# Graph network on Laplacian eigenvectors with layer norm and skip LSTMs

A Trainium2 kernel in raw Bass, and a series of changes to it. Each change is traced through the code, then its result is given.

The kernel reduces a 128 by 128 graph Laplacian to tridiagonal form in 126 Householder steps, which the tensor, vector and scalar engines share through PSUM banks 0 to 3. It brackets the eigenvalues by counting negative pivots at many shifts, builds eigenvectors, and corrects them in three refinement rounds. Two graph layers then run over eight groups of four chunks, using banks 0 to 3 and 4 to 7 in turn, and LSTMs with skips 1 to 4 follow. Each engine runs its own instruction stream, and counting semaphores order them, including the vector engine against its own earlier instructions. Some semaphores get an advance increment, so that the first waits on a fresh buffer pass.

## The inputs

The reference program's inputs, by name, type and shape:

~~~text
x: float32 [128, 128, 128]
adj: float32 [128, 128]
L0_gnn_W1: float32 [128, 128]
L0_gnn_b1: float32 [128]
L0_gnn_W2: float32 [128, 128]
L0_gnn_b2: float32 [128]
L1_gnn_Wg0: float32 [128, 128]
L1_gnn_bg0: float32 [128]
L1_gnn_Wg1: float32 [128, 128]
L1_gnn_bg1: float32 [128]
L1_gnn_Wih: float32 [4, 512, 128]
L1_gnn_Whh: float32 [4, 512, 128]
L1_gnn_bih: float32 [4, 512]
L1_gnn_bhh: float32 [4, 512]
~~~

## The kernel

This version passes the check below. Parts that the changes do not touch are left out, as marked.

~~~python
from contextlib import ExitStack
import concourse.bass as bass
from concourse import mybir
F32 = mybir.dt.float32
ALU = mybir.AluOpType
ACT = mybir.ActivationFunctionType
AX_X = mybir.AxisListType.X
N = 128
NB = 128
CB = 4
CW = CB * N
GROUP = 4
GROUPS = NB // (CB * GROUP)
SKIPS = 4
GATES = 4
EPS = 1e-5
LOAD_PARTS = 8
STEPS = N - 2
LN_PER_STEP = 2
PLAIN_STEPS = STEPS - NB // LN_PER_STEP
SHIFTS = 24
LOCAL_PASSES = 2
PASSES = 1 + LOCAL_PASSES
HALF = N // 2
REFINEMENTS = 3
CLOSE = 2e-6
DEFLATED = 3.4e-7
BIG = 1e18
TINY = 1e-30
GATE_BLOCK = (0, 2, 1, 3)
GATE_FUNC = (ACT.Sigmoid, ACT.Tanh, ACT.Sigmoid, ACT.Sigmoid)
I_, G_, F_, O_ = range(4)
LSTM_BATCHES = {1: 4, 2: 8, 3: 8, 4: 16}
def gates_of(step):
    return [I_, G_, F_, O_] if step > 0 else [I_, G_, O_]
def lstm_plan():
    plan, units, gates, prods = {}, 0, 0, 0
    for p in range(1, SKIPS + 1):
        iters = NB // LSTM_BATCHES[p] // 2
        per_gates = 2 * sum(len(gates_of(s)) for s in range(p))
        per_prods = 2 * (p - 1)
        plan[p] = dict(iters=iters, units0=units, gates0=gates, prods0=prods,
                       units=2 * p, gates=per_gates, prods=per_prods)
        units += iters * 2 * p
        gates += iters * per_gates
        prods += iters * per_prods
    return plan, units
PLAN, UNITS = lstm_plan()
def unit_offsets(stream, step):
    gates = sum(2 * len(gates_of(s)) for s in range(step)) + stream * len(gates_of(step))
    prods = 2 * (step - 1) + stream if step > 0 else 0
    return 2 * step + stream, gates, prods
def build_program(nc, x, adj, W1, b1, W2, b2, Wg0, bg0, Wg1, bg1, Wih, Whh, bih, bhh, out):
    with ExitStack() as ctx:
        def sb(name, shape):
            return ctx.enter_context(nc.sbuf_tensor(name, shape, F32))
        def sem(name):
            return ctx.enter_context(nc.semaphore(name))
        X = sb("X", [N, NB * N])
        H = sb("H", [N, NB * N])
# ... lines 61 to 66 left out
        U = sb("U", [N, N])
        U_T = sb("U_T", [N, N])
# ... lines 69 to 76 left out
        ln_stats = sb("ln_stats", [N, 6 * NB])
        ln_mean2, ln_var = sb("ln_mean2", [N, NB]), sb("ln_var", [N, NB])
        ln_scale, ln_shift = sb("ln_scale", [N, NB]), sb("ln_shift", [N, NB])
        small = sb("small", [N, 32])
        sign_tmp = sb("sign_tmp", [N, 64])
        const_cols = sb("const_cols", [N, 4])
        tiny_col, eps_col, row_index = (const_cols[:, i:i + 1] for i in range(3))
        shift_index = sb("shift_index", [N, SHIFTS])
        col_index = sb("col_index", [N, N])
        work = sb("work", [N, 12 * CW])
        taken = [0]
        def tile(width=N):
            taken[0] += width
            assert taken[0] <= 12 * CW
            return work[:, taken[0] - width:taken[0]]
# ... lines 92 to 98 left out
        Y, Y_T, LU, E = tile(), tile(), tile(), tile()
        pivots_v = pivots.rearrange("p (k s) -> p k s", s=SHIFTS)
        def slot(i):
            return work[:, i * CW:(i + 1) * CW]
# ... lines 103 to 108 left out
        Xv = X[:, :].rearrange("p (b d) -> p b d", d=N)
        Hv = H[:, :].rearrange("p (b d) -> p b d", d=N)
        staged_weights = H[:, 0:2 * SKIPS * GATES * N].rearrange("p (m c) -> p m c", c=N)
        N_BLOCKS = 2 * SKIPS * GATES
        bank = [ctx.enter_context(nc.psum_tensor(f"bank{i}", [N, 512], F32)) for i in range(8)]
        p_x, p_row, p_prod, p_q = (bank[i][:, 0:N] for i in range(4))
        p_norm2 = bank[2][:, N:N + 1]
        small_loaded, weights_loaded, x_loaded = sem("small_loaded"), sem("weights_loaded"), sem("x_loaded")
        stored, consts = sem("stored"), sem("consts")
        degree_psum, degree_ready, degree_root = sem("degree_psum"), sem("degree_ready"), sem("degree_root")
        inv_root_ready, inv_root_row = sem("inv_root_ready"), sem("inv_root_row")
        half_lap_ready, half_lap_T = sem("half_lap_ready"), sem("half_lap_T")
        setup_pe, setup_dve = sem("setup_pe"), sem("setup_dve")
        blocks_turned, blocks_copied = sem("blocks_turned"), sem("blocks_copied")
        dve_step = sem("dve_step")
        a_ready, x_col_ready, x_diag_ready, x_row_ready = sem("a_ready"), sem("x_col_ready"), sem("x_diag_ready"), sem("x_row_ready")
        e_next_ready, next_row_psum, next_row_ready = sem("e_next_ready"), sem("next_row_psum"), sem("next_row_ready")
        prod_ready, norm_ready, v_ready, tv_ready = sem("prod_ready"), sem("norm_ready"), sem("v_ready"), sem("tv_ready")
        bv_ready, vq_ready, q_ready = sem("bv_ready"), sem("vq_ready"), sem("q_ready")
        ln_var_ready, ln_std_ready, ln_scales, ln1_done = sem("ln_var_ready"), sem("ln_std_ready"), sem("ln_scales"), sem("ln1_done")
        alpha_ready, index_sum_ready, index_ready = sem("alpha_ready"), sem("index_sum_ready"), sem("index_ready")
        tri_ready, tri_rows = sem("tri_ready"), sem("tri_rows")
        fwd_pivot, bwd_pivot, fwd_recip, bwd_recip = sem("fwd_pivot"), sem("bwd_pivot"), sem("fwd_recip"), sem("bwd_recip")
        fwd_nonzero, bwd_nonzero = sem("fwd_nonzero"), sem("bwd_nonzero")
        y_norm2, y_norm, y_ready, y_turned, y_copied = sem("y_norm2"), sem("y_norm"), sem("y_ready"), sem("y_turned"), sem("y_copied")
        qy_psum, u_ready, ut_ready = sem("qy_psum"), sem("u_ready"), sem("ut_ready")
        lu_psum, lu_ready, gram_psum, rayleigh_psum = sem("lu_psum"), sem("lu_ready"), sem("gram_psum"), sem("rayleigh_psum")
# ... lines 136 to 140 left out
        stats_ready = sem("stats_ready")
        z_psum, z_ready, g0_psum, g0_biased, g0_ready = sem("z_psum"), sem("z_ready"), sem("g0_psum"), sem("g0_biased"), sem("g0_ready")
        g1_psum, g1_ready, mix_psum, state_ready = sem("g1_psum"), sem("g1_ready"), sem("mix_psum"), sem("state_ready")
        gate_psum, gate_ready, c_ready, tanh_ready = sem("gate_psum"), sem("gate_ready"), sem("c_ready"), sem("tanh_ready")
        h_ready, cell_prod = sem("h_ready"), sem("cell_prod")
        h_copied, h_turned, result_ready = sem("h_copied"), sem("h_turned"), sem("result_ready")
        GATES_AHEAD, H_AHEAD, STATES_AHEAD, X1_AHEAD = 8, 2, GROUP, GROUP
        def rows4(a):
            return a.rearrange("p (b d) -> p b d", d=N)
        def windows(p, b0, step):
            return Hv[:, bass.ds(b0, LSTM_BATCHES[p]), step:step + p * (N // p - 1) + 1:p]
        def unit(t, p):
            nb, nw = LSTM_BATCHES[p], N // p
            return t[:, 0:nb * nw].rearrange("p (b w) -> p b w", w=nw)
        block = ctx.enter_context(nc.Block())
        @block.sync
        def _(sp):
# ... lines 158 to 170 left out
            with sp.Fori(0, NB // CB) as c:
                sp.wait_ge(result_ready, c + 1)
                sp.dma_start(out[bass.ds(c * CB, CB)].rearrange("b n d -> n b d"),
                             Xv[:, bass.ds(c * CB, CB), :]).then_inc(stored, 16)
            sp.wait_ge(stored, 16 * (NB // CB))
        WEIGHT_LOADS = 16 * 12
        @block.gpsimd
        def _(gp):
# ... lines 179 to 181 left out
            pool.memset(eps_col, EPS).then_inc(consts, 1)
            pool.memset(ident[:, :], 0.0).then_inc(consts, 1)
            pool.memset(below[:, :], 1.0).then_inc(consts, 1)
            pool.iota(shift_index[:, :], [[1, SHIFTS]], base=1, channel_multiplier=0,
                      allow_small_or_imprecise_dtypes=True).then_inc(consts, 1)
# ... lines 187 to 199 left out
            with gp.Fori(1, GROUPS) as g:
                for j in range(GROUP):
                    gp.wait_ge(agg_psum, g * GROUP + (j + 1 - GROUP))
                    pool.tensor_copy(ln_slot[j], H[:, bass.ds(g * (GROUP * CW) + j * CW, CW)]).then_inc(ln_slot_ready, 1)
            gp.wait_ge(h_ready, UNITS + H_AHEAD)
            for j in range(2):
                pool.tensor_copy(ln_slot[j], H[:, j * CW:(j + 1) * CW]).then_inc(h_copied, 1)
            with gp.Fori(1, NB // CB // 2) as c:
                for j in range(2):
                    gp.wait_ge(h_turned, c * 2 + (j - 1))
                    pool.tensor_copy(ln_slot[j], H[:, bass.ds(c * (2 * CW) + j * CW, CW)]).then_inc(h_copied, 1)
        @block.scalar
        def _(act):
            A_ = nc.scalar
            act.wait_ge(degree_ready, 1)
            A_.activation(small[:, 4:5], small[:, 3:4], ACT.Sqrt).then_inc(degree_root, 1)
            act.wait_ge(consts, 10)
            A_.copy(e_next, ident[:, 1:2]).then_inc(e_next_ready, 1)
            with act.Fori(0, STEPS) as k:
                act.wait_ge(prod_ready, k + 1)
                A_.activation(small[:, 10:11], p_norm2, ACT.Sqrt, bias=tiny_col).then_inc(norm_ready, 1)
                act.wait_ge(alpha_ready, k + 1)
                A_.copy(next_row, p_row).then_inc(next_row_ready, 1)
                A_.copy(e_next, ident[:, bass.ds(k + 2, 1)]).then_inc(e_next_ready, 1)
            def ln_std():
                A_.activation(ln_var[:, :], ln_var[:, :], ACT.Sqrt, bias=eps_col, scale=1.0 / N).then_inc(ln_std_ready, 1)
            act.wait_ge(ln_var_ready, 1)
            ln_std()
            for m in range(N_BLOCKS // 4):
                act.wait_ge(blocks_turned, 4 * (m + 1))
                A_.copy(gate_weights[:, m * 512:(m + 1) * 512], bank[4 + m % 4][:, :]).then_inc(blocks_copied, 1)
            act.wait_ge(ln_scales, 2)
            with act.Fori(0, NB) as b:
                A_.activation(H[:, bass.ds(b * N, N)], X[:, bass.ds(b * N, N)], ACT.Relu,
                              bias=ln_shift[:, bass.ds(b, 1)], scale=ln_scale[:, bass.ds(b, 1)]).then_inc(ln1_done, 1)
            act.wait_ge(y_norm2, 1)
            A_.activation(small[:, 31:32], small[:, 30:31], ACT.Sqrt).then_inc(y_norm, 1)
            A_.copy(sign_tmp[:, 63:64], small[:, 30:31]).then_inc(gate_ready, GATES_AHEAD)
            A_.copy(sign_tmp[:, 62:63], small[:, 30:31]).then_inc(state_ready, STATES_AHEAD)
            A_.copy(sign_tmp[:, 61:62], small[:, 30:31]).then_inc(x1_ready, X1_AHEAD)
            act.wait_ge(vectors_ready, 1)
            with act.Fori(0, GROUPS) as g:
                for j in range(GROUP):
                    act.wait_ge(agg_psum, g * GROUP + (j + 1))
                    A_.copy(slot_a[j], bank[j][:, :]).then_inc(agg_ready, 1)
                for j in range(GROUP):
                    act.wait_ge(hidden_psum, g * GROUP + (j + 1))
                    A_.activation(slot_b[j], bank[4 + j][:, :], ACT.Relu, bias=b1_col).then_inc(hidden_ready, 1)
            act.wait_ge(ln_var_ready, 2)
            ln_std()
            act.wait_ge(ln_scales, 4)
            def normalise(g, j):
                for b in range(CB):
                    at = g * (GROUP * CB) + (j * CB + b)
                    last = A_.activation(ln_slot[j][:, b * N:(b + 1) * N], X[:, bass.ds(at * N, N)], ACT.Relu,
                                         bias=ln_shift[:, bass.ds(at, 1)], scale=ln_scale[:, bass.ds(at, 1)])
                last.then_inc(ln2_ready, 1)
            def second_layer(g, more):
                for j in range(GROUP):
                    act.wait_ge(g0_biased, g * GROUP + (j + 1))
                    A_.activation(slot_b[j], slot_b[j], ACT.Relu).then_inc(g0_ready, 1)
                if more:
                    for j in range(GROUP):
                        act.wait_ge(z_psum, g * GROUP + (j + 1))
                        normalise(g + 1, j)
                for j in range(GROUP):
                    act.wait_ge(mix_psum, g * GROUP + (j + 1))
                    A_.activation(H[:, bass.ds(g * (GROUP * CW) + j * CW, CW)], bank[4 + j][:, :], ACT.Relu).then_inc(state_ready, 1)
            for j in range(GROUP):
                normalise(0, j)
# ... lines 270 to 272 left out
            for p in range(1, SKIPS + 1):
                L = PLAN[p]
                with act.Fori(0, L['iters']) as it:
                    def gates(a, s):
                        u, g, _ = unit_offsets(a, s)
                        act.wait_ge(h_ready, it * L['units'] + (L['units0'] + u - 1 + H_AHEAD))
                        for n, gi in enumerate(gates_of(s)):
                            act.wait_ge(gate_psum, it * L['gates'] + (L['gates0'] + g + n + 1))
                            c = (p - 1) * GATES + GATE_BLOCK[gi]
                            A_.activation(unit(gate_slot[a][gi], p), unit(bank[4 * a + gi], p), GATE_FUNC[gi],
                                          bias=bias_cols[:, c:c + 1]).then_inc(gate_ready, 1)
                    def tanh_c(a, s):
                        u, _, _ = unit_offsets(a, s)
                        act.wait_ge(c_ready, it * L['units'] + (L['units0'] + u + 1))
                        A_.activation(unit(gate_slot[a][G_], p), unit(c_slot[a], p), ACT.Tanh).then_inc(tanh_ready, 1)
                    if p == 1:
                        gates(0, 0)
# ... lines 290 to 298 left out
        def _(pe):
            T = nc.tensor
            def mm(dst, lhsT, rhs, **kw):
                return T.matmul(dst, lhsT, rhs, start=kw.get("start", True), stop=kw.get("stop", True))
            pe.wait_ge(small_loaded, 16)
            pe.wait_ge(consts, 10)
            mm(bank[0][:, 0:1], adj_s[:, :], ones[:, 0:1]).then_inc(degree_psum, 1)
            pe.wait_ge(inv_root_ready, 1)
            mm(p_row, small[:, 6:7].to_broadcast([N, N]), ident[:, 0:N]).then_inc(inv_root_row, 1)
            pe.wait_ge(half_lap_ready, 1)
            T.transpose(p_x, B, ident[:, 0:N]).then_inc(half_lap_T, 1)
            with pe.Fori(0, STEPS) as k:
                pe.wait_ge(e_next_ready, k + 1)
                pe.wait_ge(a_ready, k + 1)
                mm(p_row, e_next.to_broadcast([N, N]), A).then_inc(next_row_psum, 1)
                pe.wait_ge(x_col_ready, k + 1)
                mm(bank[2][:, 0:N + 1], x_col.to_broadcast([N, N]), AX).then_inc(prod_ready, 1)
                pe.wait_ge(x_diag_ready, k + 1)
                mm(p_x, ones[:, :], x_diag).then_inc(x_row_ready, 1)
                pe.wait_ge(v_ready, k + 1)
                pe.wait_ge(q_ready, k + 1)
                mm(p_q, small[:, 14:15].to_broadcast([N, N]), Q_T).then_inc(vq_ready, 1)
            pe.wait_ge(tri_ready, 2)
            mm(p_x, ones[:, :], x_diag).then_inc(tri_rows, 1)
            mm(p_row, ones[:, :], Z).then_inc(tri_rows, 1)
            pe.wait_ge(setup_dve, 1)
            T.transpose(bank[4][:, 0:20], bias_rows[:, :], ident[0:20, 0:20]).then_inc(setup_pe, 1)
            T.transpose(bank[5][:, 0:N], adj_s[:, :], ident[:, 0:N]).then_inc(setup_pe, 1)
            pe.wait_ge(setup_dve, 2)
            mm(bank[6][:, 0:N], b2_col.to_broadcast([N, N]), ident[:, 0:N]).then_inc(setup_pe, 1)
            mm(bank[7][:, 0:N], bg1_col.to_broadcast([N, N]), ident[:, 0:N]).then_inc(setup_pe, 1)
            pe.wait_ge(setup_dve, 3)
            mm(bank[4][:, 0:N], ones[:, :], adj_T[:, :]).then_inc(setup_pe, 1)
            pe.wait_ge(setup_dve, 6)
            for m in range(N_BLOCKS):
                if m >= 16:
                    pe.wait_ge(blocks_copied, m // 4 - 3)
                T.transpose(bank[4 + m // 4 % 4][:, (m % 4) * N:(m % 4 + 1) * N], staged_weights[:, m, :],
                            ident[:, 0:N]).then_inc(blocks_turned, 1)
            pe.wait_ge(index_sum_ready, 1)
            mm(bank[2][:, 0:1], B, ones[:, 0:1]).then_inc(index_ready, 1)
            pe.wait_ge(y_ready, 1)
            T.transpose(p_x, Y_T, ident[:, 0:N]).then_inc(y_turned, 1)
            pe.wait_ge(y_copied, 1)
            mm(p_row, Q_T, Y).then_inc(qy_psum, 1)
            mm(p_prod, Y, Q_T).then_inc(qy_psum, 1)
            with pe.Fori(0, REFINEMENTS) as r:
                pe.wait_ge(u_ready, r + 1)
                pe.wait_ge(ut_ready, r + 1)
                mm(p_row, lap, U[:, :]).then_inc(lu_psum, 1)
                mm(p_x, U[:, :], U[:, :]).then_inc(gram_psum, 1)
                pe.wait_ge(lu_ready, r + 1)
                mm(p_prod, U[:, :], LU).then_inc(rayleigh_psum, 1)
                pe.wait_ge(lam_ready, r + 1)
                mm(p_q, small[:, 3:4].to_broadcast([N, N]), ident[:, 0:N]).then_inc(lam_row, 1)
                pe.wait_ge(e_ready, r + 1)
                mm(p_x, U_T[:, :], E).then_inc(correction_psum, 1)
                mm(p_row, E, U_T[:, :]).then_inc(correction_psum, 1)
            pe.wait_ge(signed_ready, 1)
            T.transpose(p_x, U_T[:, :], ident[:, 0:N]).then_inc(signed_turned, 1)
            def per_batch(dst, src, rhs):
                for b in range(CB):
                    last = mm(dst[:, b * N:(b + 1) * N], src[:, b * N:(b + 1) * N], rhs)
                return last
            pe.wait_ge(vectors_ready, 1)
            with pe.Fori(0, GROUPS) as g:
                def nth(j):
                    return g * GROUP + (j + 1)
                for j in range(GROUP):
                    pe.wait_ge(ln_slot_ready, nth(j))
                    per_batch(bank[j], ln_slot[j], U[:, :]).then_inc(agg_psum, 1)
                for j in range(GROUP):
                    pe.wait_ge(agg_ready, nth(j))
                    pe.wait_ge(x1_ready, g * GROUP + (j + 1 - GROUP + X1_AHEAD))
                    mm(bank[4 + j][:, :], w1[:, :], slot_a[j]).then_inc(hidden_psum, 1)
                for j in range(GROUP):
                    pe.wait_ge(hidden_ready, nth(j))
                    per_batch(bank[j], slot_b[j], w2[:, :]).then_inc(mlp_psum, 1)
                for j in range(GROUP):
                    pe.wait_ge(mlp_ready, nth(j))
                    mm(bank[4 + j][:, :], U_T[:, :], slot_a[j]).then_inc(back_psum, 1)
            with pe.Fori(0, GROUPS) as g:
                def nth(j):
                    return g * GROUP + (j + 1)
# ... lines 383 to 385 left out
                for j in range(GROUP):
                    pe.wait_ge(z_ready, nth(j))
                    pe.wait_ge(state_ready, g * GROUP + (j + 1 - GROUP + STATES_AHEAD))
                    mm(bank[4 + j][:, :], wg0[:, :], slot_a[j]).then_inc(g0_psum, 1)
                for j in range(GROUP):
                    pe.wait_ge(g0_ready, nth(j))
                    per_batch(bank[j], slot_b[j], wg1[:, :]).then_inc(g1_psum, 1)
                for j in range(GROUP):
                    pe.wait_ge(g1_ready, nth(j))
                    per_batch(bank[4 + j], slot_a[j], adj_T[:, :]).then_inc(mix_psum, 1)
            pe.wait_ge(state_ready, GROUPS * GROUP + STATES_AHEAD)
            for p in range(1, SKIPS + 1):
                L, nb = PLAN[p], LSTM_BATCHES[p]
                pe.wait_ge(h_ready, L['units0'] + H_AHEAD)
                with pe.Fori(0, L['iters']) as it:
                    for s in range(p):
                        for a in range(2):
                            u, g, _ = unit_offsets(a, s)
                            if s > 0:
                                pe.wait_ge(h_ready, it * L['units'] + (L['units0'] + u - 1 + H_AHEAD))
                            else:
                                behind = len(gates_of(p - 1)) if a == 0 else 0
                                pe.wait_ge(gate_ready, it * L['gates'] + (L['gates0'] + GATES_AHEAD - behind))
                            for gi in gates_of(s):
                                m = (p - 1) * GATES + GATE_BLOCK[gi]
# ... lines 411 to 417 left out
            def turn_back(j, copied, read):
                pe.wait_ge(h_copied, copied)
                if read is not None:
                    pe.wait_ge(result_ready, read)
                for b in range(CB):
                    last = mm(bank[j][:, b * N:(b + 1) * N], ln_slot[j][:, b * N:(b + 1) * N], ident[:, 0:N])
                last.then_inc(h_turned, 1)
# ... lines 425 to 431 left out
        def _(dve):
            V = nc.vector
            done = [0]
            def then(ins):
                done[0] += 1
                ins.then_inc(dve_step, 1)
                dve.wait_ge(dve_step, done[0])
            def c(i):
                return small[:, i:i + 1]
            def stt(dst, in0, scalar, in1, op0, op1):
                return V.scalar_tensor_tensor(dst, in0, scalar, in1, op0, op1)
            def diagonal(dst, src):
                return V.tensor_tensor_reduce(scratch, src, ident[:, 0:N], 1.0, 0.0, ALU.mult, ALU.add, dst)
# ... lines 445 to 452 left out
            then(stt(c(2), c(1), -1.0, c(0), ALU.mult, ALU.add))
            V.tensor_scalar(c(3), c(2), 1.0, None, ALU.add).then_inc(degree_ready, 1)
            dve.wait_ge(degree_root, 1)
            then(V.reciprocal(c(5), c(4)))
# ... lines 457 to 467 left out
            then(V.tensor_tensor(lap, B, p_x, ALU.add))
            V.memset(c(31), 0.0).then_inc(h_ready, H_AHEAD)
            V.tensor_copy(A, lap).then_inc(a_ready, 1)
            V.tensor_tensor(x_col, lap[:, 0:1], below[:, 0:1], ALU.mult).then_inc(x_col_ready, 1)
            V.tensor_copy(Q_T, ident[:, 0:N]).then_inc(q_ready, 1)
            before, OPS = done[0], 12
            sgn, neg_abs, sigma, nonzero, v_col = c(11), c(12), c(10), c(13), c(14)
            alpha, beta, nden, rden, ntau, tv_col, bv = c(15), c(16), c(17), c(18), c(19), c(20), c(21)
            next_v, next_b = c(8), c(9)
            def reflect(k, with_stats):
                step = [0]
                def ops(ins):
                    step[0] += 1
                    ins.then_inc(dve_step, 1)
                def after(n):
                    dve.wait_ge(dve_step, k * OPS + (before + n))
                dve.wait_ge(x_col_ready, k + 1)
                V.tensor_scalar(x_diag, ident[:, 0:N], x_col, None, ALU.mult).then_inc(x_diag_ready, 1)
                if with_stats:
                    for i in range(LN_PER_STEP):
                        b = k * LN_PER_STEP + (i - PLAIN_STEPS * LN_PER_STEP)
                        V.bn_stats(ln_stats[:, bass.ds(b * 6, 6)], X[:, bass.ds(b * N, N)])
                dve.wait_ge(next_row_psum, k + 1)
                V.tensor_copy(alpha, p_row[:, bass.ds(k, 1)]).then_inc(alpha_ready, 1)
                dve.wait_ge(alpha_ready, k + 1)
                ops(stt(neg_abs, alpha, -1.0, alpha, ALU.mult, ALU.min))
                ops(V.tensor_scalar(sgn, alpha, 0.0, 2.0, ALU.is_ge, ALU.mult))
                after(2)
                dve.wait_ge(norm_ready, k + 1)
                ops(stt(nden, neg_abs, sigma, sigma, ALU.subtract, ALU.mult))
                ops(stt(beta, sgn, -1.0, sigma, ALU.add, ALU.mult))
                ops(stt(nonzero, neg_abs, neg_abs, p_norm2, ALU.mult, ALU.is_lt))
                after(3)
                ops(V.reciprocal(rden, nden))
                after(4)
                stt(v_col, ident[:, bass.ds(k + 1, 1)], beta, x_col, ALU.mult, ALU.add).then_inc(v_ready, 1)
                dve.wait_ge(next_row_ready, k + 1)
                ops(stt(Z, next_row, beta, p_prod, ALU.mult, ALU.add))
                after(6)
                dve.wait_ge(v_ready, k + 1)
                stt(tv_col, v_col, rden, nonzero, ALU.mult, ALU.mult).then_inc(tv_ready, 1)
                ops(V.tensor_tensor(ntau, rden, nonzero, ALU.mult))
                dve.wait_ge(x_row_ready, k + 1)
                ops(V.tensor_tensor(p_x[:, bass.ds(k + 1, 1)], alpha, beta, ALU.add))
                after(7)
                dve.wait_ge(tv_ready, k + 1)
                ops(stt(B, Z, tv_col, A, ALU.mult, ALU.add))
                ops(stt(next_v, alpha, beta, below[:, bass.ds(k + 1, 1)], ALU.add, ALU.mult))
                after(10)
                V.tensor_tensor_reduce(scratch, B, p_x, ntau, 0.0, ALU.mult, ALU.add, bv).then_inc(bv_ready, 1)
                ops(V.tensor_tensor(next_b, B[:, bass.ds(k + 1, 1)], below[:, bass.ds(k + 1, 1)], ALU.mult))
                after(12)
                dve.wait_ge(bv_ready, k + 1)
                stt(x_col, next_v, bv, next_b, ALU.mult, ALU.add).then_inc(x_col_ready, 1)
                stt(A, p_x, bv, B, ALU.mult, ALU.add).then_inc(a_ready, 1)
                dve.wait_ge(vq_ready, k + 1)
                stt(Q_T, p_q, tv_col, Q_T, ALU.mult, ALU.add).then_inc(q_ready, 1)
                assert step[0] == OPS
            with dve.Fori(0, PLAIN_STEPS) as k:
# ... lines 527 to 531 left out
            dve.wait_ge(a_ready, STEPS + 1)
            V.tensor_tensor(x_diag, ident[:, 0:N], A, ALU.mult).then_inc(tri_ready, 1)
            V.tensor_tensor(Z, ident[:, 1:N + 1], A, ALU.mult).then_inc(tri_ready, 1)
            def ln_variance():
                def half(i):
                    return ln_stats[:, i:6 * (NB - 1) + i + 1:6]
                then(V.tensor_tensor(ln_var[:, :], half(1), half(4), ALU.subtract))
                then(stt(ln_var[:, :], ln_var[:, :], N / 4.0, ln_var[:, :], ALU.mult, ALU.mult))
                then(V.tensor_tensor(ln_var[:, :], ln_var[:, :], half(2), ALU.add))
                then(V.tensor_tensor(ln_mean2[:, :], half(1), half(4), ALU.add))
                V.tensor_tensor(ln_var[:, :], ln_var[:, :], half(5), ALU.add).then_inc(ln_var_ready, 1)
            def ln_factors(n):
                dve.wait_ge(ln_std_ready, n)
                V.reciprocal(ln_scale[:, :], ln_var[:, :]).then_inc(ln_scales, 1)
                dve.wait_ge(ln_scales, 2 * n - 1)
                stt(ln_shift[:, :], ln_mean2[:, :], -0.5, ln_scale[:, :], ALU.mult, ALU.mult).then_inc(ln_scales, 1)
# ... lines 548 to 562 left out
            dve.wait_ge(setup_dve, 2)
            V.tensor_scalar(bg0_term[:, :], bank[4][:, 0:N], bg0_col, None, ALU.mult).then_inc(setup_dve, 1)
            then(stt(scratch, e_row, -1.0, e_row, ALU.mult, ALU.mult))
            then(V.tensor_scalar(neg_e2, scratch, 1e-30, None, ALU.subtract))
# ... lines 567 to 573 left out
            then(V.tensor_tensor(width, tmp, low, ALU.subtract))
            def nonzero_pivot(pivot):
                return V.tensor_scalar(pivot, pivot, TINY, None, ALU.add)
            def count_negative(ps, go):
# ... lines 578 to 582 left out
                for k in range(1, HALF):
                    q = N - 1 - k
                    dve.wait_ge(fwd_pivot, ps * HALF + k)
                    nonzero_pivot(pivots_v[:, k - 1, :]).then_inc(fwd_nonzero, 1)
                    dve.wait_ge(bwd_pivot, ps * HALF + k)
                    nonzero_pivot(pivots_v[:, q + 1, :]).then_inc(bwd_nonzero, 1)
                    dve.wait_ge(fwd_nonzero, ps * (HALF - 1) + k)
                    V.reciprocal(recips[:, 0:SHIFTS], pivots_v[:, k - 1, :]).then_inc(fwd_recip, 1)
                    dve.wait_ge(bwd_nonzero, ps * (HALF - 1) + k)
                    V.reciprocal(recips[:, SHIFTS:2 * SHIFTS], pivots_v[:, q + 1, :]).then_inc(bwd_recip, 1)
                    dve.wait_ge(fwd_recip, ps * (HALF - 1) + k)
                    stt(pivots_v[:, k, :], recips[:, 0:SHIFTS], neg_e2[:, k - 1:k], pivots_v[:, k, :],
                        ALU.mult, ALU.add).then_inc(fwd_pivot, 1)
                    dve.wait_ge(bwd_recip, ps * (HALF - 1) + k)
                    stt(pivots_v[:, q, :], recips[:, SHIFTS:2 * SHIFTS], neg_e2[:, q:q + 1], pivots_v[:, q, :],
                        ALU.mult, ALU.add).then_inc(bwd_pivot, 1)
                dve.wait_ge(fwd_pivot, ps * HALF + HALF)
                dve.wait_ge(bwd_pivot, ps * HALF + HALF)
                go(nonzero_pivot(pivots_v[:, HALF - 1, :]))
                go(V.reciprocal(recips[:, 0:SHIFTS], pivots_v[:, HALF - 1, :]))
                go(stt(pivots_v[:, HALF, :], recips[:, 0:SHIFTS], neg_e2[:, HALF - 1:HALF], pivots_v[:, HALF, :],
                       ALU.mult, ALU.add))
                go(V.tensor_scalar(pivots, pivots, 0.0, None, ALU.is_lt))
                go(V.tensor_reduce(counts, pivots.rearrange("p (k s) -> p s k", s=SHIFTS), AX_X, ALU.add))
            then(V.tensor_scalar(cell, width, 1.0 / (N * SHIFTS), None, ALU.mult))
# ... lines 608 to 611 left out
            then(V.tensor_tensor(pivots.rearrange("p (s j) -> p s j", s=SHIFTS),
                                 col_index[:, :].unsqueeze(1).to_broadcast([N, SHIFTS, N]),
                                 counts.unsqueeze(2).to_broadcast([N, SHIFTS, N]), ALU.is_ge))
            V.tensor_reduce(B, pivots.rearrange("p (s j) -> p j s", s=SHIFTS), AX_X, ALU.add).then_inc(index_sum_ready, 1)
            dve.wait_ge(index_ready, 1)
            then(stt(tmp, bank[2][:, 0:1], cell, low, ALU.mult, ALU.add))
            then(V.tensor_copy(low, tmp))
            then(V.tensor_copy(width, cell))
            pass0, PASS_OPS = done[0], 12
            with dve.Fori(1, PASSES) as ps:
                step = [0]
                def then_pass(ins):
                    step[0] += 1
                    ins.then_inc(dve_step, 1)
                    dve.wait_ge(dve_step, ps * PASS_OPS + (pass0 - PASS_OPS + step[0]))
                then_pass(V.tensor_scalar(cell, width, 1.0 / (SHIFTS + 1), None, ALU.mult))
                then_pass(V.tensor_scalar(shifts, shift_index[:, :], cell, low, ALU.mult, ALU.add))
# ... lines 629 to 642 left out
            for k in range(1, N):
                q = N - 1 - k
                dve.wait_ge(fwd_pivot, pivots0 + k)
                nonzero_pivot(q_fwd[:, k - 1:k]).then_inc(fwd_nonzero, 1)
                dve.wait_ge(bwd_pivot, pivots0 + k)
                nonzero_pivot(q_bwd[:, q + 1:q + 2]).then_inc(bwd_nonzero, 1)
                dve.wait_ge(fwd_nonzero, recips0 + k)
                V.reciprocal(r_fwd[:, k - 1:k], q_fwd[:, k - 1:k]).then_inc(fwd_recip, 1)
# ... lines 651 to 683 left out
            def s(a, b):
                return sign_tmp[:, a:b]
# ... lines 686 to 702 left out
            def choose(dst, tmp_, flag, yes, no):
                then(V.tensor_tensor(tmp_, yes, no, ALU.subtract))
                then(V.tensor_tensor(dst, tmp_, flag, ALU.mult))
                then(V.tensor_tensor(dst, dst, no, ALU.add))
# ... lines 707 to 712 left out
            dve.wait_ge(qy_psum, 2)
            V.tensor_copy(U[:, :], p_row).then_inc(u_ready, 1)
            V.tensor_copy(U_T[:, :], p_prod).then_inc(ut_ready, 1)
            refine0, REFINE_OPS = done[0], 14
            with dve.Fori(0, REFINEMENTS) as r:
                step = [0]
                def then_refine(ins):
                    step[0] += 1
                    ins.then_inc(dve_step, 1)
                    dve.wait_ge(dve_step, r * REFINE_OPS + (refine0 + step[0]))
                R, lam_col, gap = Z, c(3), x_diag
                dve.wait_ge(lu_psum, r + 1)
                V.tensor_copy(LU, p_row).then_inc(lu_ready, 1)
                dve.wait_ge(gram_psum, r + 1)
                then_refine(diagonal(c(0), p_x))
# ... lines 728 to 747 left out
                V.tensor_tensor(U[:, :], U[:, :], p_x, ALU.add).then_inc(u_ready, 1)
                V.tensor_tensor(U_T[:, :], U_T[:, :], p_row, ALU.add).then_inc(ut_ready, 1)
                assert step[0] == REFINE_OPS
            done[0] = refine0 + REFINEMENTS * REFINE_OPS
            dve.wait_ge(ut_ready, REFINEMENTS + 1)
            V.tensor_scalar(U_T[:, :], U_T[:, :], sign, None, ALU.mult).then_inc(signed_ready, 1)
            dve.wait_ge(signed_turned, 1)
            V.tensor_copy(U[:, :], p_x).then_inc(vectors_ready, 1)
            def per_row(t):
                return t[:, :].unsqueeze(1).to_broadcast([N, CB, N])
            with dve.Fori(0, GROUPS) as g:
                for j in range(GROUP):
                    dve.wait_ge(mlp_psum, g * GROUP + (j + 1))
                    V.tensor_tensor(rows4(slot_a[j]), rows4(bank[j][:, :]), per_row(b2_row), ALU.add).then_inc(mlp_ready, 1)
                for j in range(GROUP):
                    chunk = X[:, bass.ds(g * (GROUP * CW) + j * CW, CW)]
                    dve.wait_ge(back_psum, g * GROUP + (j + 1))
                    V.tensor_tensor(chunk, chunk, bank[4 + j][:, :], ALU.add).then_inc(x1_ready, 1)
                    dve.wait_ge(x1_ready, g * GROUP + (j + 1 + X1_AHEAD))
                    dve.wait_ge(x_loaded, 16 * LOAD_PARTS)
                    for b in range(CB):
                        at = g * (GROUP * CB) + (j * CB + b)
                        last = V.bn_stats(ln_stats[:, bass.ds(at * 6, 6)], X[:, bass.ds(at * N, N)])
                last.then_inc(stats_ready, 1)
            dve.wait_ge(stats_ready, GROUPS)
# ... lines 773 to 801 left out
                    def hidden_state(a, s_):
                        u, _, _ = unit_offsets(a, s_)
                        dve.wait_ge(tanh_ready, it * L['units'] + (L['units0'] + u + 1))
                        dst = unit(h_slot[a], p) if s_ < p - 1 else windows(p, it * (2 * nb) + a * nb, p - 1)
                        V.tensor_tensor(dst, unit(gate_slot[a][O_], p), unit(gate_slot[a][G_], p), ALU.mult).then_inc(h_ready, 1)
# ... lines 807 to 821 left out
_INS = ['x', 'adj', 'L0_gnn_W1', 'L0_gnn_b1', 'L0_gnn_W2', 'L0_gnn_b2', 'L1_gnn_Wg0', 'L1_gnn_bg0', 'L1_gnn_Wg1',
        'L1_gnn_bg1', 'L1_gnn_Wih', 'L1_gnn_Whh', 'L1_gnn_bih', 'L1_gnn_bhh']
_OUTS = [((NB, N, N), 'float32')]
def kernel(**inputs):
# ... lines 826 to 831 left out
    for name in _INS:
        a = _np.ascontiguousarray(inputs[name])
        arrays[f"in_{name}_dram"] = a
        args.append(nc.dram_tensor(f"in_{name}_dram", a.shape, _mybir.dt.from_np(a.dtype), kind="ExternalInput").ap())
    for i, (shape, dtype) in enumerate(_OUTS):
        dt = _mybir.dt.from_np(_np.dtype(dtype))
        args.append(nc.dram_tensor(f"out_{i}_dram", shape, dt, kind="ExternalOutput").ap())
# ... lines 839 to 842 left out
~~~

## The check

Each version is built for the chip and then run in the instruction-level simulator with its race detector on. The run must end, and the outputs must be finite and agree with the reference within bounds. A version can fail by a data race (a PSUM bank conflict among them), a semaphore race, a deadlock, NaN or inf, wrong values, a read of memory that it has not written, or a refusal by the build. The simulator fills memory that was never written with NaN and refuses most reads of bytes that still belong to an earlier tile.

## Change 1, to the kernel above

This one passes the check and is taken as given; some later changes start from it.

~~~diff
--- before.py
+++ after.py
@@ -18,7 +18,7 @@
 STEPS = N - 2
 LN_PER_STEP = 2
 PLAIN_STEPS = STEPS - NB // LN_PER_STEP
-SHIFTS = 24
+SHIFTS = 16
 LOCAL_PASSES = 2
 PASSES = 1 + LOCAL_PASSES
 HALF = N // 2
@@ -80,6 +80,7 @@
         small = sb("small", [N, 32])
         sign_tmp = sb("sign_tmp", [N, 64])
         const_cols = sb("const_cols", [N, 4])
+        e_now, below_now = sign_tmp[:, 60:61], sign_tmp[:, 59:60]
         tiny_col, eps_col, row_index = (const_cols[:, i:i + 1] for i in range(3))
         shift_index = sb("shift_index", [N, SHIFTS])
         col_index = sb("col_index", [N, N])
@@ -112,7 +113,7 @@
         N_BLOCKS = 2 * SKIPS * GATES
         bank = [ctx.enter_context(nc.psum_tensor(f"bank{i}", [N, 512], F32)) for i in range(8)]
         p_x, p_row, p_prod, p_q = (bank[i][:, 0:N] for i in range(4))
-        p_norm2 = bank[2][:, N:N + 1]
+        p_norm2, p_alpha = bank[2][:, N:N + 1], bank[4][:, 0:1]
         small_loaded, weights_loaded, x_loaded = sem("small_loaded"), sem("weights_loaded"), sem("x_loaded")
         stored, consts = sem("stored"), sem("consts")
         degree_psum, degree_ready, degree_root = sem("degree_psum"), sem("degree_ready"), sem("degree_root")
@@ -126,6 +127,7 @@
         prod_ready, norm_ready, v_ready, tv_ready = sem("prod_ready"), sem("norm_ready"), sem("v_ready"), sem("tv_ready")
         bv_ready, vq_ready, q_ready = sem("bv_ready"), sem("vq_ready"), sem("q_ready")
         ln_var_ready, ln_std_ready, ln_scales, ln1_done = sem("ln_var_ready"), sem("ln_std_ready"), sem("ln_scales"), sem("ln1_done")
+        alpha_psum, columns_ready = sem("alpha_psum"), sem("columns_ready")
         alpha_ready, index_sum_ready, index_ready = sem("alpha_ready"), sem("index_sum_ready"), sem("index_ready")
         tri_ready, tri_rows = sem("tri_ready"), sem("tri_rows")
         fwd_pivot, bwd_pivot, fwd_recip, bwd_recip = sem("fwd_pivot"), sem("bwd_pivot"), sem("fwd_recip"), sem("bwd_recip")
@@ -216,9 +218,13 @@
             act.wait_ge(consts, 10)
             A_.copy(e_next, ident[:, 1:2]).then_inc(e_next_ready, 1)
             with act.Fori(0, STEPS) as k:
+                act.wait_ge(x_col_ready, k + 1)
+                A_.activation(x_diag, ident[:, 0:N], ACT.Copy, scale=x_col).then_inc(x_diag_ready, 1)
+                A_.copy(e_now, ident[:, bass.ds(k + 1, 1)]).then_inc(columns_ready, 1)
+                A_.copy(below_now, below[:, bass.ds(k + 1, 1)]).then_inc(columns_ready, 1)
                 act.wait_ge(prod_ready, k + 1)
                 A_.activation(small[:, 10:11], p_norm2, ACT.Sqrt, bias=tiny_col).then_inc(norm_ready, 1)
-                act.wait_ge(alpha_ready, k + 1)
+                act.wait_ge(next_row_psum, k + 1)
                 A_.copy(next_row, p_row).then_inc(next_row_ready, 1)
                 A_.copy(e_next, ident[:, bass.ds(k + 2, 1)]).then_inc(e_next_ready, 1)
             def ln_std():
@@ -309,10 +315,11 @@
             T.transpose(p_x, B, ident[:, 0:N]).then_inc(half_lap_T, 1)
             with pe.Fori(0, STEPS) as k:
                 pe.wait_ge(e_next_ready, k + 1)
+                pe.wait_ge(x_col_ready, k + 1)
+                mm(p_alpha, x_col.to_broadcast([N, N]), e_next).then_inc(alpha_psum, 1)
                 pe.wait_ge(a_ready, k + 1)
+                mm(bank[2][:, 0:N + 1], x_col.to_broadcast([N, N]), AX).then_inc(prod_ready, 1)
                 mm(p_row, e_next.to_broadcast([N, N]), A).then_inc(next_row_psum, 1)
-                pe.wait_ge(x_col_ready, k + 1)
-                mm(bank[2][:, 0:N + 1], x_col.to_broadcast([N, N]), AX).then_inc(prod_ready, 1)
                 pe.wait_ge(x_diag_ready, k + 1)
                 mm(p_x, ones[:, :], x_diag).then_inc(x_row_ready, 1)
                 pe.wait_ge(v_ready, k + 1)
@@ -481,17 +488,16 @@
                     ins.then_inc(dve_step, 1)
                 def after(n):
                     dve.wait_ge(dve_step, k * OPS + (before + n))
-                dve.wait_ge(x_col_ready, k + 1)
-                V.tensor_scalar(x_diag, ident[:, 0:N], x_col, None, ALU.mult).then_inc(x_diag_ready, 1)
                 if with_stats:
                     for i in range(LN_PER_STEP):
                         b = k * LN_PER_STEP + (i - PLAIN_STEPS * LN_PER_STEP)
                         V.bn_stats(ln_stats[:, bass.ds(b * 6, 6)], X[:, bass.ds(b * N, N)])
-                dve.wait_ge(next_row_psum, k + 1)
-                V.tensor_copy(alpha, p_row[:, bass.ds(k, 1)]).then_inc(alpha_ready, 1)
+                dve.wait_ge(alpha_psum, k + 1)
+                V.tensor_copy(alpha, p_alpha).then_inc(alpha_ready, 1)
                 dve.wait_ge(alpha_ready, k + 1)
                 ops(stt(neg_abs, alpha, -1.0, alpha, ALU.mult, ALU.min))
                 ops(V.tensor_scalar(sgn, alpha, 0.0, 2.0, ALU.is_ge, ALU.mult))
+                dve.wait_ge(columns_ready, k * 2 + 2)
                 after(2)
                 dve.wait_ge(norm_ready, k + 1)
                 ops(stt(nden, neg_abs, sigma, sigma, ALU.subtract, ALU.mult))
~~~

## Change 2, on top of change 1

~~~diff
--- before.py
+++ after.py
@@ -18,7 +18,7 @@
 STEPS = N - 2
 LN_PER_STEP = 2
 PLAIN_STEPS = STEPS - NB // LN_PER_STEP
-SHIFTS = 16
+SHIFTS = 24
 LOCAL_PASSES = 2
 PASSES = 1 + LOCAL_PASSES
 HALF = N // 2
@@ -492,8 +492,8 @@
                     for i in range(LN_PER_STEP):
                         b = k * LN_PER_STEP + (i - PLAIN_STEPS * LN_PER_STEP)
                         V.bn_stats(ln_stats[:, bass.ds(b * 6, 6)], X[:, bass.ds(b * N, N)])
-                dve.wait_ge(alpha_psum, k + 1)
-                V.tensor_copy(alpha, p_alpha).then_inc(alpha_ready, 1)
+                dve.wait_ge(next_row_psum, k + 1)
+                V.tensor_copy(alpha, p_row[:, bass.ds(k, 1)]).then_inc(alpha_ready, 1)
                 dve.wait_ge(alpha_ready, k + 1)
                 ops(stt(neg_abs, alpha, -1.0, alpha, ALU.mult, ALU.min))
                 ops(V.tensor_scalar(sgn, alpha, 0.0, 2.0, ALU.is_ge, ALU.mult))
~~~

The change takes `alpha` from column `k` of `p_row` after `next_row_psum`, in place of `p_alpha` after `alpha_psum`, and sets `SHIFTS` to 24. Two things are to be checked: whether the vector engine's wait on `next_row_psum` still orders its later reads of `x_col`, and whether the copy into `alpha` and the scalar engine's copy into `next_row` are kept apart on the bank of `p_row`.

The vector engine itself writes step `k`'s `x_col`, with an `x_col_ready` increment. The tensor engine passes `pe.wait_ge(x_col_ready, k + 1)` ahead of the `p_alpha` matmul, and the `p_row` matmul stands two matmuls later in an order in which matmuls complete. `next_row_psum` at `k + 1` therefore implies that `x_col` is complete, and the later reads are covered.

`p_row` is `bank[1][:, 0:N]`, on all 128 partitions. When `next_row_psum` reaches `k + 1` it releases two instructions together: the scalar engine's `A_.copy(next_row, p_row)` and the vector engine's copy of `p_row[:, bass.ds(k, 1)]`. In step 0 the scalar engine has waited in the loop on `x_col_ready`, `prod_ready` and `next_row_psum`, none raised by the `alpha` copy. The vector engine waits on `columns_ready`, `norm_ready` and `next_row_ready` only after that copy.

Neither read is ordered against the other. The Trainium skill's PSUM page says that two engines reading one bank and quadrant collide even on different bytes, so this is a data race on bank 1.

Verdict: it fails with a data race.

Result: the version failed with a data race.

~~~text
PsumBankConflict: PSUM bank conflict (core 0): DVE READ(bank1) and the earlier Activation READ(bank1) both use PSUM bank 1, partitions 0-31, and nothing orders them: the earlier instruction is Activation instruction #7 and engine DVE is only synchronized with Activation instructions through #2. Two engines may not access one 2048-byte PSUM bank within the same 32-partition quadrant at the same time, reads included and whether or not their bytes overlap (here partitions 0-127 on Activation and 0-127 on DVE): the bank is one single-ported RAM per partition and the hardware does not arbitrate. On trn2 the NEFF runs to completion and NRT reports TRAINIUM_NC_ERROR_TYPE_PSUM_COLLISION (NRT_EXEC_COMPLETED_WITH_ERR, code 1004), a colliding read can return corrupted data and a colliding Activation or DVE write is mostly dropped; measured for every pairing of a PE write, an Activation read or write and a DVE read or write in one block, clean across quadrants and across banks. Order the two with a semaphore wait, or put them on different banks. (neuron-cc's scheduler fences such pairs, in a pass concourse does not run; Tile serializes the accesses to each PSUM bank.)
[cut]
~~~

## Change 3, on top of change 1

~~~diff
--- before.py
+++ after.py
@@ -18,7 +18,7 @@
 STEPS = N - 2
 LN_PER_STEP = 2
 PLAIN_STEPS = STEPS - NB // LN_PER_STEP
-SHIFTS = 16
+SHIFTS = 24
 LOCAL_PASSES = 2
 PASSES = 1 + LOCAL_PASSES
 HALF = N // 2
@@ -506,24 +506,21 @@
                 after(3)
                 ops(V.reciprocal(rden, nden))
                 after(4)
-                stt(v_col, ident[:, bass.ds(k + 1, 1)], beta, x_col, ALU.mult, ALU.add).then_inc(v_ready, 1)
+                stt(v_col, e_now, beta, x_col, ALU.mult, ALU.add).then_inc(v_ready, 1)
                 dve.wait_ge(next_row_ready, k + 1)
                 ops(stt(Z, next_row, beta, p_prod, ALU.mult, ALU.add))
-                after(6)
                 dve.wait_ge(v_ready, k + 1)
                 stt(tv_col, v_col, rden, nonzero, ALU.mult, ALU.mult).then_inc(tv_ready, 1)
                 ops(V.tensor_tensor(ntau, rden, nonzero, ALU.mult))
                 dve.wait_ge(x_row_ready, k + 1)
                 ops(V.tensor_tensor(p_x[:, bass.ds(k + 1, 1)], alpha, beta, ALU.add))
-                after(7)
                 dve.wait_ge(tv_ready, k + 1)
                 ops(stt(B, Z, tv_col, A, ALU.mult, ALU.add))
-                ops(stt(next_v, alpha, beta, below[:, bass.ds(k + 1, 1)], ALU.add, ALU.mult))
+                ops(stt(next_v, alpha, beta, below_now, ALU.add, ALU.mult))
                 after(10)
                 V.tensor_tensor_reduce(scratch, B, p_x, ntau, 0.0, ALU.mult, ALU.add, bv).then_inc(bv_ready, 1)
-                ops(V.tensor_tensor(next_b, B[:, bass.ds(k + 1, 1)], below[:, bass.ds(k + 1, 1)], ALU.mult))
+                ops(V.tensor_tensor(next_b, B[:, bass.ds(k + 1, 1)], below_now, ALU.mult))
                 after(12)
-                dve.wait_ge(bv_ready, k + 1)
                 stt(x_col, next_v, bv, next_b, ALU.mult, ALU.add).then_inc(x_col_ready, 1)
                 stt(A, p_x, bv, B, ALU.mult, ALU.add).then_inc(a_ready, 1)
                 dve.wait_ge(vq_ready, k + 1)
~~~

The change drops `after(6)`, `after(7)` and the wait on `bv_ready` from `reflect`, reads `e_now` and `below_now` in place of slices of `ident` and `below`, and sets `SHIFTS` to 24. Two things are to be checked: whether the remaining waits cover the writes of `rden`, `Z` and `bv` before their reads, and whether `e_now` and `below_now` hold step `k`'s columns at every read.

`rden` is operation 6 of a step, and `stt(v_col, ...)` is issued after it on the vector engine's strict FIFO queue. `dve.wait_ge(v_ready, k + 1)` waits for `v_col` to complete, so `rden` and `nonzero` are finished before `tv_col` and `ntau` read them. `Z`, operation 7, precedes `tv_col`, and `dve.wait_ge(tv_ready, k + 1)` stands before the `B` update that reads `Z`. `bv` comes from `tensor_tensor_reduce`; `next_b`, operation 12, is issued behind it, and `after(12)` waits for `next_b` before `x_col` reads `bv`. Each read keeps a completion wait on a later instruction of the same queue.

The scalar engine fills `e_now` and `below_now` from column `k + 1` after `x_col_ready` reaches `k + 1`, raising `columns_ready` twice. The vector engine waits for `k * 2 + 2`, ahead of `v_col`, `next_v` and `next_b`. The next copies need `x_col_ready` at `k + 2`, and that increment belongs to the `x_col` write behind `after(12)`. All three reads therefore see step `k`'s columns.

Verdict: it passes the check.

Result: the version passed the check.

## Change 4, to the kernel above

~~~diff
--- before.py
+++ after.py
@@ -598,7 +598,6 @@
                         ALU.mult, ALU.add).then_inc(bwd_pivot, 1)
                 dve.wait_ge(fwd_pivot, ps * HALF + HALF)
                 dve.wait_ge(bwd_pivot, ps * HALF + HALF)
-                go(nonzero_pivot(pivots_v[:, HALF - 1, :]))
                 go(V.reciprocal(recips[:, 0:SHIFTS], pivots_v[:, HALF - 1, :]))
                 go(stt(pivots_v[:, HALF, :], recips[:, 0:SHIFTS], neg_e2[:, HALF - 1:HALF], pivots_v[:, HALF, :],
                        ALU.mult, ALU.add))
@@ -617,7 +616,7 @@
             then(stt(tmp, bank[2][:, 0:1], cell, low, ALU.mult, ALU.add))
             then(V.tensor_copy(low, tmp))
             then(V.tensor_copy(width, cell))
-            pass0, PASS_OPS = done[0], 12
+            pass0, PASS_OPS = done[0], 11
             with dve.Fori(1, PASSES) as ps:
                 step = [0]
                 def then_pass(ins):
~~~

The change removes the `nonzero_pivot` call on `pivots_v[:, HALF - 1, :]` ahead of the joining reciprocal in `count_negative`, and lowers `PASS_OPS` from 12 to 11. Two things are to be checked: whether `PASS_OPS` equals the number of `then_pass` increments in one pass, and whether the pivot at `HALF - 1` can never be zero when `V.reciprocal` reads it.

`then_pass` adds one to `dve_step` and waits for `ps * PASS_OPS + (pass0 - PASS_OPS + step[0])`. At `ps` 1 the constant cancels; at `ps` 2 the threshold has risen by `PASS_OPS`, which must equal one pass's increments. The kernel above counts 12 with the removed `go` call among them, so 11 remain. The reciprocal still follows `dve.wait_ge(fwd_pivot, ps * HALF + HALF)`, whose last increment is the write of `pivots_v[:, 63, :]`, so its input is complete.

An exact cancellation can still leave that pivot at +0, and its reciprocal is then +inf. `neg_e2` is -e² minus 1e-30, strictly negative, so the product is -inf and never 0 · inf. The backward pivot added to it is finite, because the earlier pivots still pass through `nonzero_pivot`. `pivots_v[:, HALF, :]` becomes -inf, which `ALU.is_lt` counts as one negative, while the zero counts as none. A tiny positive pivot with an ordinary e² gives the same two signs. Only zeros and ones reach `tensor_reduce`, so no NaN or inf leaves the count; whether the check accepts the inf inside it, should an exact cancellation occur, is left open.

Verdict: it passes the check.

Result: the version passed the check.

## Change 5, to the kernel above

~~~diff
--- before.py
+++ after.py
@@ -144,7 +144,7 @@
         gate_psum, gate_ready, c_ready, tanh_ready = sem("gate_psum"), sem("gate_ready"), sem("c_ready"), sem("tanh_ready")
         h_ready, cell_prod = sem("h_ready"), sem("cell_prod")
         h_copied, h_turned, result_ready = sem("h_copied"), sem("h_turned"), sem("result_ready")
-        GATES_AHEAD, H_AHEAD, STATES_AHEAD, X1_AHEAD = 8, 2, GROUP, GROUP
+        GATES_AHEAD, H_AHEAD, STATES_AHEAD = 8, 2, GROUP
         def rows4(a):
             return a.rearrange("p (b d) -> p b d", d=N)
         def windows(p, b0, step):
@@ -236,7 +236,6 @@
             A_.activation(small[:, 31:32], small[:, 30:31], ACT.Sqrt).then_inc(y_norm, 1)
             A_.copy(sign_tmp[:, 63:64], small[:, 30:31]).then_inc(gate_ready, GATES_AHEAD)
             A_.copy(sign_tmp[:, 62:63], small[:, 30:31]).then_inc(state_ready, STATES_AHEAD)
-            A_.copy(sign_tmp[:, 61:62], small[:, 30:31]).then_inc(x1_ready, X1_AHEAD)
             act.wait_ge(vectors_ready, 1)
             with act.Fori(0, GROUPS) as g:
                 for j in range(GROUP):
@@ -369,7 +368,6 @@
                     per_batch(bank[j], ln_slot[j], U[:, :]).then_inc(agg_psum, 1)
                 for j in range(GROUP):
                     pe.wait_ge(agg_ready, nth(j))
-                    pe.wait_ge(x1_ready, g * GROUP + (j + 1 - GROUP + X1_AHEAD))
                     mm(bank[4 + j][:, :], w1[:, :], slot_a[j]).then_inc(hidden_psum, 1)
                 for j in range(GROUP):
                     pe.wait_ge(hidden_ready, nth(j))
@@ -763,7 +761,7 @@
                     chunk = X[:, bass.ds(g * (GROUP * CW) + j * CW, CW)]
                     dve.wait_ge(back_psum, g * GROUP + (j + 1))
                     V.tensor_tensor(chunk, chunk, bank[4 + j][:, :], ALU.add).then_inc(x1_ready, 1)
-                    dve.wait_ge(x1_ready, g * GROUP + (j + 1 + X1_AHEAD))
+                    dve.wait_ge(x1_ready, g * GROUP + (j + 1))
                     dve.wait_ge(x_loaded, 16 * LOAD_PARTS)
                     for b in range(CB):
                         at = g * (GROUP * CB) + (j * CB + b)
~~~

The change removes `X1_AHEAD`: the scalar engine's advance increment of `x1_ready`, the tensor engine's wait on it before the `w1` matmul, and the offset in the vector engine's wait. Two things are to be checked: whether the vector engine's new `x1_ready` threshold is reached only by the add into `chunk`, and whether the previous group's `bank[4 + j]` has been read before the `w1` matmul overwrites it.

`V.tensor_tensor(chunk, chunk, bank[4 + j][:, :], ALU.add)` raises `x1_ready` once for each chunk, four times a group. With the advance of 4 gone, the count stands at `g * GROUP + j` before chunk `j`'s add and reaches `g * GROUP + (j + 1)` when it completes. The wait ahead of `bn_stats` is exact.

That add is also the last reader of `bank[4 + j]` in its group. In group 1 the tensor engine's path to the `w1` matmul into `bank[4]` holds `pe.wait_ge(ln_slot_ready, nth(j))` and `pe.wait_ge(agg_ready, nth(j))`. The first is raised by the pool engine after `agg_psum`, the second by the scalar engine's copy of `bank[j]`; neither depends on group 0's adds into `chunk`. The newest vector work the tensor engine has waited for is `mlp_ready` at 4, group 0's fourth bias add, and the add that reads `bank[4]` comes next on the vector queue.

So the `w1` matmul may write bank 4 while that add reads it, or before, losing the back product. This is a data race at `g` 1, `j` 0.

Verdict: it fails with a data race.

Result: the version failed with a data race.

~~~text
PsumBankConflict: PSUM bank conflict (core 0): PE WRITE(bank4) and the earlier DVE READ(bank4) both use PSUM bank 4, partitions 0-31, and nothing orders them: the earlier instruction is DVE instruction #4884 and engine PE is only synchronized with DVE instructions through #4883. Two engines may not access one 2048-byte PSUM bank within the same 32-partition quadrant at the same time, reads included and whether or not their bytes overlap (here partitions 0-127 on DVE and 0-127 on PE): the bank is one single-ported RAM per partition and the hardware does not arbitrate. On trn2 the NEFF runs to completion and NRT reports TRAINIUM_NC_ERROR_TYPE_PSUM_COLLISION (NRT_EXEC_COMPLETED_WITH_ERR, code 1004), a colliding read can return corrupted data and a colliding Activation or DVE write is mostly dropped; measured for every pairing of a PE write, an Activation read or write and a DVE read or write in one block, clean across quadrants and across banks. Order the two with a semaphore wait, or put them on different banks. (neuron-cc's scheduler fences such pairs, in a pass concourse does not run; Tile serializes the accesses to each PSUM bank.)
[cut]
~~~

## Change 6, on top of change 3

~~~diff
--- before.py
+++ after.py
@@ -18,7 +18,7 @@
 STEPS = N - 2
 LN_PER_STEP = 2
 PLAIN_STEPS = STEPS - NB // LN_PER_STEP
-SHIFTS = 24
+SHIFTS = 16
 LOCAL_PASSES = 2
 PASSES = 1 + LOCAL_PASSES
 HALF = N // 2
@@ -488,6 +488,8 @@
                     ins.then_inc(dve_step, 1)
                 def after(n):
                     dve.wait_ge(dve_step, k * OPS + (before + n))
+                dve.wait_ge(x_col_ready, k + 1)
+                V.tensor_scalar(x_diag, ident[:, 0:N], x_col, None, ALU.mult).then_inc(x_diag_ready, 1)
                 if with_stats:
                     for i in range(LN_PER_STEP):
                         b = k * LN_PER_STEP + (i - PLAIN_STEPS * LN_PER_STEP)
~~~

The change puts back the vector engine's `x_col_ready` wait and its write of `x_diag` with an `x_diag_ready` increment, beside the scalar engine's own, and sets `SHIFTS` to 16. Two things are to be checked: whether `x_diag_ready` at `k + 1` means that step `k`'s `x_diag` is complete, and whether the writes of `x_diag` by the two engines are ordered against each other and the matmul's read.

`x_diag_ready` now gets two increments a step, one from the vector engine's `tensor_scalar` and one from the scalar engine's `activation`, while `pe.wait_ge(x_diag_ready, k + 1)` counts one. In step 0 either writer alone meets the threshold of 1. In step 1 the threshold of 2 is met by step 0's increments, so the matmul can read the previous diagonal. The count no longer stands for a complete `x_diag`.

Both writers cover the same 128 columns, and the wait just ahead of each is `x_col_ready` at `k + 1`. In step 0 that increment belongs to the `x_col` write before the loop. The vector engine's `x_diag` write comes after it, behind the copy into `Q_T`, so the scalar engine's wait says nothing about it. No wait between the two orders the writes.

The unordered pair is met first: both writes become ready on `x_col_ready` 1, while the stale read needs step 1. The two writes store equal products, so on a chip the harm would come from the surplus count. The check sees a data race between the writes of `x_diag`.

Verdict: it fails with a data race.

Result: the version failed with a data race.

~~~text
RaceCondition: Single-core race (core 0)
WRITE(work) without proper synchronization with prior op WRITE(work) which is DVE instruction #22, but this WRITE is only synchronized with DVE instructions through #20.
Prior Instruction I-1818 : DVE TensorScalarPtr wait:S[x_col_ready]>=R[DVE_tmp_1815] out=[dt.float32@work_set+897:[[6144, 128], [1, 128]]] in=[dt.float32@ident_set:[[130, 128], [1, 128]], dt.float32@work_set+256:[[6144, 128], [1, 1]]] op0=AluOpType.mult reverse0=False op1=AluOpType.bypass reverse1=False apply_transpose=False is_tensor_scalar_addr=False is_scalar_tensor_tensor=False is_tensor_tensor_scan=False negate_second_output=False  update:S[x_diag_ready]++1
[cut]
~~~

## Change 7, to the kernel above

~~~diff
--- before.py
+++ after.py
@@ -763,7 +763,7 @@
                     chunk = X[:, bass.ds(g * (GROUP * CW) + j * CW, CW)]
                     dve.wait_ge(back_psum, g * GROUP + (j + 1))
                     V.tensor_tensor(chunk, chunk, bank[4 + j][:, :], ALU.add).then_inc(x1_ready, 1)
-                    dve.wait_ge(x1_ready, g * GROUP + (j + 1 + X1_AHEAD))
+                    dve.wait_ge(x1_ready, g * GROUP + (j + 1))
                     dve.wait_ge(x_loaded, 16 * LOAD_PARTS)
                     for b in range(CB):
                         at = g * (GROUP * CB) + (j * CB + b)
~~~

The change removes `X1_AHEAD` from the vector engine's wait on `x1_ready` before `bn_stats`, and leaves the scalar engine's advance increment and the tensor engine's wait as they are. Two things are to be checked: whether `x1_ready` at the new threshold implies that the add into `chunk` has completed before `bn_stats` reads `X`, and whether the tensor engine's `x1_ready` threshold still matches the increments made.

`A_.copy(sign_tmp[:, 61:62], small[:, 30:31]).then_inc(x1_ready, X1_AHEAD)` puts `x1_ready` at 4 before the groups start, and each add into `chunk` raises it by one. In group 0, chunk 0, the new wait asks for 1. The advance already gives 4 with no add complete, so the wait passes at once. In general the threshold `g * GROUP + (j + 1)` asks only for adds up to four chunks earlier. `back_psum` orders older vector work through `mlp_ready`, and `x_loaded` counts loads. Nothing makes `bn_stats` wait for the add issued just before it, whose output in `X` it reads.

The tensor engine's threshold is `g * GROUP + (j + 1)` once `GROUP` and `X1_AHEAD` cancel. Group 0 needs 1 to 4, all from the advance; group 1 needs 5 to 8, that is group 0's adds, so that wait still matches.

The Trainium skill's VectorE page says that the pipeline drain does not make a same-engine read-after-write safe. The read of `X` by the first `bn_stats` is therefore a data race.

Verdict: it fails with a data race.

Result: the version failed with a data race.

~~~text
RaceCondition: Single-core race (core 0)
READ(X) without proper synchronization with prior op WRITE(X) which is DVE instruction #4884, but this READ is only synchronized with DVE instructions through #4880.
Prior Instruction I-5644 : DVE TensorTensor out=[dt.float32@X_set:R[DVE_tmp_5649][[16384, 128], [1, 512]]] in=[dt.float32@X_set:R[DVE_tmp_5649][[16384, 128], [1, 512]], dt.float32@bank4_set:[[512, 128], [1, 512]]] op=AluOpType.add  update:S[x1_ready]++1
Current Instruction I-5653 : DVE BNStats out=[dt.float32@ln_stats_set:R[DVE_tmp_5666][[768, 128], [1, 6]]] in=[dt.float32@X_set:R[DVE_tmp_5660][[16384, 128], [1, 128]]] 
~~~
